# A change to a kernel

A Trainium2 kernel in raw Bass. Each change is traced through the code before it is run; then its result is given, and at the end why.

## The inputs

From the reference program:

~~~python
kernel_name = 'mk_cond_resid_d2_seqx_r2_6c9119'
~~~

The reference program's inputs, by name, type and shape:

~~~text
x: float32 [8, 1024, 512]
cond_1024: float32 [8, 512]
L0_cond_base_up: float32 [512, 512]
L0_cond_base_down: float32 [512, 512]
L0_cond_ln_gamma: float32 [512]
L0_cond_ln_beta: float32 [512]
L0_cond_W1: float32 [512, 512]
L0_cond_bias1: float32 [512]
L0_cond_W2: float32 [512, 16384]
L0_cond_bias2: float32 [16384]
L1_cond_Wx: float32 [512, 2048]
L1_cond_Wh: float32 [512, 2048]
L1_cond_b: float32 [2048]
~~~

## The kernel

This version passes the check below. Parts that the changes do not touch are left out, as marked.

~~~python
from contextlib import ExitStack
import concourse.bass as bass
from concourse import mybir
ALU = mybir.AluOpType
ACT = mybir.ActivationFunctionType
F32 = mybir.dt.float32
F16 = mybir.dt.float16
U32 = mybir.dt.uint32
AX_X = mybir.AxisListType.X
RMAX = bass.bass_isa.ReduceOp.max
P = 128
LN_EPS = 1e-5
H_SCALE = 2.0 ** 15
W_TOP = 2.0 ** 14
MAX_FLOOR = 2.0 ** -40
EXPONENT_BITS = 0x7F800000
def lowrank_mixer_then_lstm(nc, x, cond, base_up, base_down, ln_gamma, ln_beta, W1, bias1,
                            W2, bias2, Wx, Wh, b, out):
    NB, T, D = x.shape
    KC = D // P
    G = Wh.shape[1] // D
    R = W2.shape[1] // D // 4
    NG4 = G * D
    TB = 32
    NBLK = T // TB
    NCB = G * KC
    TOK = NB * TB
    TT = TOK // P
    BPT = NB // TT
    WCH = W2.shape[1] // 512
    DBL = 512 // R
    BR = NB * R
    assert (NB, KC, G, R, NCB, TT) == (8, 4, 4, 8, 16, 2) and D == 512
    adapt_dram = nc.dram_tensor("adapt_scratch", [WCH, NB, R, DBL], F32).ap()
    def lanes(w):
        return [w[P * q:P * (q + 1), :].rearrange("(B p) n -> p B n", p=32) for q in range(KC)]
    def in_lanes(ap):
        return ap.rearrange("a (q B p) -> a q B p", q=KC, B=KC)
    def lane_view(ap):
        return ap.rearrange("a (B q p) -> a q B p", q=KC, B=KC)
    with ExitStack() as ctx:
        def sb(name, shape, dt):
            return ctx.enter_context(nc.sbuf_tensor(name, shape, dt))
        def sem(name):
            return ctx.enter_context(nc.semaphore(name))
        banks = [ctx.enter_context(nc.psum_tensor(f"bank{i}", [P, 512], F32)) for i in range(8)]
        pace = {e: sem(f"pace_{e}") for e in ("sp", "pool", "dve")}
# ... lines 48 to 64 left out
        arena = sb("arena", [P, 24200], F32)
        at = [0]
        def take(parts, *dims):
            n = 1
            for d in dims:
                n *= d
            v = arena[0:parts, at[0]:at[0] + n]
            at[0] += n
            if len(dims) == 1:
                return v
            names = "abcd"[:len(dims)]
            return v.rearrange(f"z ({' '.join(names)}) -> z {' '.join(names)}", **dict(zip(names[1:], dims[1:])))
# ... lines 77 to 134 left out
        with nc.Block() as block:
            @block.sync
            def _(sp):
                sp.dma_start(cond_sb, cond).then_inc(ld_cond, 16)
                sp.dma_start(gam, ln_gamma.partition_broadcast(NB)).then_inc(ld_small, 16)
                sp.dma_start(bet, ln_beta.partition_broadcast(NB)).then_inc(ld_small, 16)
                sp.dma_start(w1_sb, W1.rearrange("(c p) n -> p c n", p=P)).then_inc(ld_w1, 16)
                sp.dma_start(bup, base_up.rearrange("(c p) n -> p c n", p=P)).then_inc(ld_bup, 16)
                for q, rows in enumerate(lanes(Wh)):
                    sp.dma_start(wh32[32 * q:32 * q + 32], rows).then_inc(ld_wh, 16)
                for q, rows in enumerate(lanes(Wx)):
                    sp.dma_start(wx32[32 * q:32 * q + 32], rows).then_inc(ld_wx, 16)
                for q, rows in enumerate(lanes(base_down)):
                    sp.dma_start(based[32 * q:32 * q + 32], rows).then_inc(ld_based, 16)
                sp.wait_ge(ld_wx, 16 * KC)
                sp.wait_ge(ld_based, 16 * KC)
            @block.gpsimd
            def _(pool):
                nc.gpsimd.memset(ident[:], 0.0).then_inc(ident_zero, 1)
                pool.wait_ge(ident_zero, 1)
                nc.gpsimd.affine_select(out=ident[:], in_=ident[:], compare_op=ALU.not_equal, fill=1.0,
                                        base=0, pattern=[[-1, P]], channel_multiplier=1).then_inc(ident_ok, 1)
                nc.gpsimd.memset(own[:], 1.0).then_inc(own_step, 1)
                pool.wait_ge(own_step, 1)
                nc.gpsimd.affine_select(out=own[:], in_=own[:], compare_op=ALU.is_ge, fill=0.0, base=0,
                                        pattern=[[-R, NB], [0, TB]], channel_multiplier=1).then_inc(own_step, 1)
                pool.wait_ge(own_step, 2)
                nc.gpsimd.affine_select(out=own[:], in_=own[:], compare_op=ALU.is_ge, fill=0.0, base=R - 1,
                                        pattern=[[R, NB], [0, TB]], channel_multiplier=-1).then_inc(own_step, 1)
                with nc.allow_non_contiguous_dma("512 bias values, once"):
                    pool.dma_start(b1_sb, bias1.rearrange("(c p) -> p c", p=P)).then_inc(ld_bias, 16)
                bv = b.rearrange("(g q h c p) -> h c g q p", g=G, q=KC, h=2, c=2)
                for h in range(2):
                    for c in range(2):
                        pool.dma_start(brow[8 * h + c:8 * h + c + 7:2, :].rearrange("g (q p) -> g q p", q=KC),
                                       bv[h, c]).then_inc(ld_bias, 16)
                pool.wait_ge(wmax_ok, 5)
                nc.gpsimd.partition_all_reduce(wexp, winv, P, RMAX).then_inc(wmax_all, 1)
            @block.vector
            def _(dve):
                nc.vector.memset(banks[2][:], 0.0)
                nc.vector.memset(banks[3][:], 0.0).then_inc(h0_zero, 1)
                dve.wait_ge(ld_cond, 16)
                nc.vector.tensor_copy(lane_view(cond_l), in_lanes(cond_sb)).then_inc(cond_l_ok, 1)
                nc.vector.bn_stats(stats, cond_sb).then_inc(ln_step, 1)
                dve.wait_ge(ln_step, 1)
                nc.vector.bn_aggr(mv, stats).then_inc(ln_step, 1)
                dve.wait_ge(ln_step, 2)
                nc.vector.tensor_scalar(veps, mv[:, 1:2], LN_EPS, None, ALU.add).then_inc(ln_step, 1)
                dve.wait_ge(sdev_ok, 1)
                nc.vector.reciprocal(rstd, sdev).then_inc(ln_step, 1)
                dve.wait_ge(ln_step, 4)
                nc.vector.tensor_scalar(newt[:, 0:1], rstd, rstd, veps, ALU.mult, ALU.mult).then_inc(ln_step, 1)
                dve.wait_ge(ln_step, 5)
                nc.vector.tensor_scalar(newt[:, 1:2], newt[:, 0:1], -0.5, 1.5, ALU.mult, ALU.add).then_inc(ln_step, 1)
                dve.wait_ge(ln_step, 6)
                nc.vector.tensor_scalar(rstd, rstd, newt[:, 1:2], None, ALU.mult).then_inc(ln_step, 1)
                dve.wait_ge(ln_step, 7)
                nc.vector.tensor_scalar(cn, cond_sb, mv[:, 0:1], rstd, ALU.subtract, ALU.mult).then_inc(ln_step, 1)
                dve.wait_ge(ln_step, 8)
                dve.wait_ge(ld_small, 16 * 2)
                nc.vector.tensor_tensor(cn, cn, gam, ALU.mult).then_inc(ln_step, 1)
                dve.wait_ge(ln_step, 9)
                nc.vector.tensor_tensor(cn, cn, bet, ALU.add).then_inc(cn_ok, 1)
                dve.wait_ge(condT_ps, 1)
                nc.vector.tensor_copy(condT, banks[1][:, 0:KC * NB].rearrange("p (c n) -> p c n", c=KC)).then_inc(condT_ok, 1)
                dve.wait_ge(cT_ps, 1)
                nc.vector.tensor_copy(cT, banks[0][:, 0:KC * NB].rearrange("p (c n) -> p c n", c=KC)).then_inc(cT_ok, 1)
                for lc in range(KC):
                    dve.wait_ge(bup_ps, lc + 1)
                    nc.vector.tensor_scalar(lane_view(baseu[:, lc, :]), in_lanes(banks[4 + lc][:]), H_SCALE, None,
                                            ALU.mult).then_inc(bup_ok, 1)
                dve.wait_ge(ld_wh, 16 * KC)
                for kb in range(KC):
# ... lines 209 to 219 left out
                dve.wait_ge(ws_step, 3)
                nc.vector.tensor_scalar(w_scale[:], winv, W_TOP, None, ALU.mult).then_inc(ws_step, 1)
                nc.vector.tensor_scalar(w_scale_h[:], winv, 0.5 * W_TOP, None, ALU.mult).then_inc(ws_step, 1)
                nc.vector.tensor_scalar(z_units[:], winv, W_TOP * H_SCALE, None, ALU.mult).then_inc(ws_step, 1)
                nc.vector.tensor_scalar(gate_scale[:], wexp, 1.0 / (W_TOP * H_SCALE), None, ALU.mult).then_inc(ws_step, 1)
                dve.wait_ge(ws_step, 7)
                for kb in range(KC):
                    for lo, hi, sc in ((0, 3 * D, w_scale_h), (3 * D, 4 * D, w_scale)):
                        nc.vector.tensor_scalar(wh_hi[:, kb, lo:hi], wh32[:, kb, lo:hi], sc[:, 0:1], None,
                                                ALU.mult).then_inc(whi_ok, 1)
                for kb in range(KC):
                    dve.wait_ge(whi_ok, 2 * kb + 2)
                    for lo, hi, sc in ((0, 3 * D, w_scale_h), (3 * D, 4 * D, w_scale)):
                        nc.vector.scalar_tensor_tensor(out=wh_lo[:, kb, lo:hi], in0=wh32[:, kb, lo:hi], scalar=sc[:, 0:1],
                                                       in1=wh_hi[:, kb, lo:hi], op0=ALU.mult,
                                                       op1=ALU.subtract).then_inc(wlo_ok, 1)
                nc.vector.tensor_scalar(bias_z[:], banks[1][:, 64:64 + NCB], z_units[:, 0:1], None,
                                        ALU.mult).then_inc(bz_ok, 1)
                dve.wait_ge(bz_ok, 1)
                for half in range(2):
                    nc.vector.tensor_scalar(bias_z[:, 8 * half:8 * half + 6], bias_z[:, 8 * half:8 * half + 6], 0.5, None,
                                            ALU.mult).then_inc(bz_ok, 1)
                dve.wait_ge(h0_ps, 1)
                for half in range(2):
                    nc.vector.transpose(h0_t[:, half].rearrange("p a b -> p (a b)"), banks[2 + half][:, 0:256]).then_inc(h0_tr, 1)
                dve.wait_ge(h0_tr, 2)
                for half in range(2):
                    nc.vector.tensor_scalar(h0_z[:, 8 * half:8 * half + 6, :], h0_t[:, half, 0:6, 0:NB], z_units[:, 0:1], 0.5,
                                            ALU.mult, ALU.mult).then_inc(h0_ok, 1)
                    nc.vector.tensor_scalar(h0_z[:, 8 * half + 6:8 * half + 8, :], h0_t[:, half, 6:8, 0:NB],
                                            z_units[:, 0:1], None, ALU.mult).then_inc(h0_ok, 1)
            @block.scalar
            def _(act):
                act.wait_ge(ln_step, 3)
                nc.scalar.activation(sdev, veps, ACT.Sqrt).then_inc(sdev_ok, 1)
                act.wait_ge(ld_bias, 16 * 5)
                for i in range(KC):
                    act.wait_ge(hid_ps, i + 1)
                    nc.scalar.activation(hidT[:, i, :], banks[0][:, 64 + i * NB:64 + (i + 1) * NB], ACT.Gelu,
                                         bias=b1_sb[:, i:i + 1]).then_inc(hid_ok, 1)
                act.wait_ge(ld_wx, 16 * KC)
                for kb in range(KC):
                    for g in range(G):
                        for half in range(2):
                            cb = 8 * half + 2 * g
                            src = wx32[:, kb, g * D:(g + 1) * D].rearrange("p (q h c l) -> p h c q l", q=KC, h=2, c=2)
                            nc.scalar.activation(wx_l[:, kb, cb:cb + 2, :].rearrange("p c (q l) -> p c q l", q=KC),
                                                 src[:, half], ACT.Copy, scale=0.5 if g < 3 else 1.0).then_inc(wx_ok, 1)
            @block.tensor
            def _(pe):
# ... lines 270 to 273 left out
                pe.wait_ge(ld_bias, 16 * 5)
                nc.tensor.transpose(banks[1][:, 64:64 + NCB], brow, ident[0:NCB, 0:NCB]).then_inc(condT_ps, 1)
                pe.wait_ge(ld_bup, 16)
                for lc in range(KC):
# ... lines 278 to 306 left out
        NW = 4
# ... lines 308 to 316 left out
        with nc.Block() as block:
            @block.sync
            def _(sp):
                for i in range(NW):
                    sp.dma_start(w2_sb[i], w2_v[i]).then_inc(ld_w2[i], 16)
                    sp.dma_start(b2_sb[i], bias2_v[i].partition_broadcast(NB)).then_inc(ld_w2[i], 16)
                with sp.Fori(1, WCH // NW) as r:
                    for i in range(NW):
                        sp.wait_ge(ad_ok, (r - 1) * NW + (i + 1))
                        sp.sem_inc(pace["sp"], 1)
                        sp.dma_start(w2_sb[i], w2_v[bass.ds(r * NW + i, 1)].rearrange("a p c n -> p (a c) n")).then_inc(ld_w2[i], 16)
                        sp.dma_start(b2_sb[i], bias2_v[bass.ds(r * NW + i, 1), :].rearrange("a n -> (a n)").partition_broadcast(NB)
                                     ).then_inc(ld_w2[i], 16)
            @block.tensor
            def _(pe):
                def turn(r, first):
                    for i in range(NW):
                        pe.wait_ge(ld_w2[i], r * 32 + 32)
                        if i == 0 and not first:
                            pe.wait_ge(ad_ok, r * NW)
                        for c in range(KC):
                            mm = nc.tensor.matmul(banks[i][0:NB, :], hidT[:, c, :], w2_sb[i][:, c, :],
                                                  start=(c == 0), stop=(c == KC - 1))
                        mm.then_inc(ad_ps, 1)
                turn(0, True)
                with pe.Fori(1, WCH // NW) as r:
                    turn(r, False)
            @block.vector
            def _(dve):
                def turn(r, first):
                    for i in range(NW):
                        dve.wait_ge(ad_ps, r * NW + (i + 1))
                        if not first:
                            dve.wait_ge(st_ad[i], r * 16)
                        nc.vector.tensor_tensor(ad_sb[i].rearrange("b r d -> b d r"),
                                                banks[i][0:NB, :].rearrange("b (d r) -> b d r", r=R),
                                                b2_sb[i].rearrange("b (d r) -> b d r", r=R), ALU.add).then_inc(ad_ok, 1)
                turn(0, True)
                with dve.Fori(1, WCH // NW) as r:
                    turn(r, False)
            @block.scalar
            def _(act):
                with act.Fori(0, WCH // NW) as r:
                    for i in range(NW):
                        act.wait_ge(ad_ok, r * NW + (i + 1))
                        act.dma_start(adapt_dram[bass.ds(r * NW + i, 1)].rearrange("a b r d -> (a b) r d"),
                                      ad_sb[i]).then_inc(st_ad[i], 16)
                for i in range(NW):
                    act.wait_ge(st_ad[i], 16 * WCH // NW)
        at[0] = 0
        a2_t = take(BR, D)
# ... lines 368 to 374 left out
        with nc.Block() as block:
            @block.sync
            def _(sp):
                ad_v = adapt_dram.rearrange("(j q h) b r (c p) -> j h c (b r) q p", j=4, q=KC, c=2)
                for j, dst in ((1, b1_t), (3, b2_t[:])):
                    sp.dma_start(dst.rearrange("r (w d) -> r w d", d=DBL),
                                 adapt_dram[8 * j:8 * j + 8].rearrange("w b r d -> (b r) w d")).then_inc(ld_nat, 16)
                for j, dst in ((2, a2_t), (0, a1_raw)):
                    for B in range(KC):
                        sp.dma_start(dst[:, B * P:(B + 1) * P].rearrange("r (q p) -> r q p", q=KC),
                                     ad_v[j, B // 2, B % 2]).then_inc(ld_lane, 16)
                sp.wait_ge(ld_nat, 32)
                sp.wait_ge(ld_lane, 16 * 2 * KC)
            @block.tensor
            def _(pe):
                pe.wait_ge(ld_nat, 32)
                pe.wait_ge(ld_lane, 16 * 2 * KC)
                for k in range(KC):
                    mm = nc.tensor.transpose(banks[0][:, k * BR:(k + 1) * BR], a2_t[:, k * P:(k + 1) * P], ident[0:BR, 0:BR])
                mm.then_inc(fac_ps, 1)
                for k in range(KC):
                    mm = nc.tensor.transpose(banks[1][:, k * BR:(k + 1) * BR], b1_t[:, k * P:(k + 1) * P], ident[0:BR, 0:BR])
                mm.then_inc(fac_ps, 1)
            @block.vector
            def _(dve):
                for i, dst in enumerate((a2_c, b1_c)):
                    dve.wait_ge(fac_ps, i + 1)
                    nc.vector.tensor_copy(dst[:], banks[i][:, 0:KC * BR].rearrange("p (k r) -> p k r", k=KC)).then_inc(fac_ok, 1)
                dve.wait_ge(ld_lane, 16 * 2 * KC)
                nc.vector.tensor_scalar(a1_t[:], a1_raw, H_SCALE, None, ALU.mult).then_inc(a1_ok, 1)
        at[0] = 0
        XS = 4
        xz = take(P, NCB, NB, 2 * TB)
        x2s = take(P, XS * KC, TOK)
        hs = take(P, KC, NB, 2 * TB)
        xn = take(P, TT, D)
        xl = take(P, TT, D)
        xT = take(P, KC, TOK)
        midT = take(P, KC, TOK)
        um = take(BR, NB, TB)
        vm = take(BR, NB, TB)
        y_t = take(P, P)
        y_n = [take(P, D) for _ in range(TT)]
        h_st = sb("h_st", [P, 2, KC, 2 * NB], F16)
        zt = [sb(f"zt{i}", [P, 8, 32], F32) for i in range(2)]
        u = [sb(f"u{i}", [P, 8, NB], F32) for i in range(2)]
        z = [sb(f"z{i}", [P, 8, NB], F32) for i in range(2)]
        gt = [sb(f"gt{i}", [P, 8, NB], F32) for i in range(2)]
        os_ = [sb(f"os{i}", [P, 2, NB], F32) for i in range(2)]
        fc = [sb(f"fc{i}", [P, 2, NB], F32) for i in range(2)]
        ig = [sb(f"ig{i}", [P, 2, NB], F32) for i in range(2)]
        cell2 = [sb(f"cell2_{i}", [P, 2, NB], F32) for i in range(2)]
        tc = [sb(f"tc{i}", [P, 2, NB], F32) for i in range(2)]
        def pair(name):
            return [sem(f"{name}0"), sem(f"{name}1")]
        state_ok = sem("state_ok")
        z_ps = pair("z_ps")
        zt_ok = pair("zt_ok")
        u_ok = pair("u_ok")
        z_ok = pair("z_ok")
        gt_ok = pair("gt_ok")
        os_ok = pair("os_ok")
        ig_ok = pair("ig_ok")
        cell_ok = pair("cell_ok")
        tc_ok = pair("tc_ok")
        h32_ok = pair("h32_ok")
        h_ok = pair("h_ok")
        proj_ps = sem("proj_ps")
        proj_ok = sem("proj_ok")
        h0_in = sem("h0_in")
        ld_xn = sem("ld_xn")
        xl_ok = sem("xl_ok")
        xT_ps = sem("xT_ps")
        xT_ok = sem("xT_ok")
        um_ps = sem("um_ps")
        um_ok = sem("um_ok")
        mid_ps = sem("mid_ps")
        mid_ok = sem("mid_ok")
# ... lines 453 to 456 left out
        y_add = sem("y_add")
# ... lines 458 to 470 left out
        def mix_out(i):
            return mix_bank[i % 3]
        MID_AT, OUT_AT, MIX_END = 7, 20, 30
        TERMS = KC + 1
        def last_step(base, k):
            return base + (TERMS * k + TERMS - 1) // 2
        with nc.Block() as block:
            @block.sync
            def _(sp):
                def load_x(m):
                    for bt in range(NB):
                        sp.dma_start(xn[TB * (bt % BPT):TB * (bt % BPT + 1), bt // BPT, :],
                                     x_v[bass.ds(m & (NBLK - 1), 1), bt].rearrange("m t d -> (m t) d")).then_inc(ld_xn, 16)
                def store_y(n, tt):
                    sp.wait_ge(y_ok, n * (TT * KC) + (tt * KC + KC + 1))
                    sp.sem_inc(pace["sp"], 1)
                    for i in range(BPT):
                        sp.dma_start(out_v[bass.ds((n + NBLK - 1) & (NBLK - 1), 1), tt * BPT + i].rearrange(
                            "m t d -> (m t) d"), y_n[tt][TB * i:TB * (i + 1), :]).then_inc(st_y, 16)
                    sp.wait_ge(st_y, n * (16 * NB) + 16 * BPT * (tt + 1))
                    sp.sem_inc(y_free[tt], 1)
                load_x(0)
                for m in range(1, 4):
                    sp.wait_ge(xl_ok, TT * m)
                    load_x(m)
                for tt in range(TT):
                    sp.sem_inc(y_free[tt], 1)
                with sp.Fori(0, NBLK) as n:
                    store_y(n, 0)
                    sp.wait_ge(xl_ok, n * TT + TT * 4)
                    sp.sem_inc(pace["sp"], 1)
                    load_x(n + 4)
                    store_y(n, 1)
                for tt in range(TT):
                    store_y(NBLK, tt)
                sp.wait_ge(ld_xn, 16 * NB * (NBLK + 4))
                sp.wait_ge(st_y, 16 * NB * (NBLK + 1))
            @block.gpsimd
            def _(pool):
                def x_lanes(m):
                    pool.wait_ge(ld_xn, m * (16 * NB) + 16 * NB)
                    if not isinstance(m, int) or m > 0:
                        pool.wait_ge(xT_ps, m * KC)
                    pool.sem_inc(pace["pool"], 1)
                    for tt in range(TT):
                        nc.gpsimd.tensor_copy(lane_view(xl[:, tt, :]), in_lanes(xn[:, tt, :])).then_inc(xl_ok, 1)
                def y_sum(n, k):
                    tt, B = k // KC, k % KC
                    pool.wait_ge(y_ps, n * (TT * KC) + (k + 1))
                    nc.gpsimd.tensor_tensor(
                        y_t.rearrange("p (b t) -> p b t", t=TB),
                        hs_t[:, B * NB + tt * BPT:B * NB + (tt + 1) * BPT, bass.ds(((n + 1) & 1) * TB, TB)],
                        x2s_t[:, bass.ds(((n + 3) & (XS - 1)) * (KC * NB) + (B * NB + tt * BPT), BPT), :],
                        ALU.add).then_inc(y_add, 1)
                def h_complete(n):
                    pool.wait_ge(h_ok[0], n * TB + 1)
                    pool.wait_ge(h_ok[1], n * TB + 1)
                    pool.sem_inc(pace["pool"], 1)
                for m in range(3):
                    x_lanes(m)
                pool.wait_ge(state_ok, 7)
                with pool.Fori(0, NBLK) as n:
                    h_complete(n)
                    for k in range(TT * KC):
                        y_sum(n, k)
                        if k == KC:
                            x_lanes(n + 3)
                h_complete(NBLK)
                for k in range(TT * KC):
                    y_sum(NBLK, k)
            @block.tensor
            def _(pe):
                def mix(m, s):
                    if s < KC:
                        B = s
                        if B == 0:
                            pe.wait_ge(xl_ok, m * TT + TT)
                        if B < 3:
                            if not isinstance(m, int) or m > 0:
                                pe.wait_ge(x2_ok, m * KC)
                        else:
                            pe.wait_ge(xT_ok, m * KC + 1)
                        for tt in range(TT):
                            mm = nc.tensor.transpose(mix_out(B)[:, tt * P:(tt + 1) * P],
                                                     xl[:, tt, B * P:(B + 1) * P], ident[:])
                        mm.then_inc(xT_ps, 1)
                    if s in (5, 6):
                        pe.wait_ge(xT_ok, m * KC + KC)
                        for B in (2 * (s - 5), 2 * (s - 5) + 1):
                            mm = nc.tensor.matmul(mix_out(4)[0:BR, 0:TOK], a2_c[:, B, :], xT[:, B, :],
                                                  start=(B == 0), stop=(B == KC - 1))
                        if s == 6:
                            mm.then_inc(um_ps, 1)
                    if MID_AT <= s < MID_AT + TERMS * KC // 2:
                        for i in (2 * (s - MID_AT), 2 * (s - MID_AT) + 1):
                            lc, term = i // TERMS, i % TERMS
                            if term == 0 and lc == 2:
                                pe.wait_ge(um_ok, m + 1)
                            if term == 0 and lc == 3:
                                pe.wait_ge(mid_ok, m * KC + 1)
                            if term < KC:
                                mm = nc.tensor.matmul(mix_out(5 + lc)[:, 0:TOK], based[:, term, lc * P:(lc + 1) * P],
                                                      xT[:, term, :], start=(term == 0), stop=False)
                            else:
                                if lc == 0:
                                    pe.wait_ge(um_ok, m + 1)
                                nc.tensor.matmul(mix_out(5 + lc)[:, 0:TOK], b2_t[:, lc * P:(lc + 1) * P],
                                                 um.rearrange("p b t -> p (b t)"), start=False,
                                                 stop=True).then_inc(mid_ps, 1)
                    if s in (18, 19):
                        pe.wait_ge(mid_ok, m * KC + KC)
                        for lc in (2 * (s - 18), 2 * (s - 18) + 1):
                            mm = nc.tensor.matmul(mix_out(9)[0:BR, 0:TOK], b1_c[:, lc, :], midT[:, lc, :],
                                                  start=(lc == 0), stop=(lc == KC - 1))
                        if s == 19:
                            mm.then_inc(vm_ps, 1)
                    if OUT_AT <= s < OUT_AT + TERMS * KC // 2:
                        for i in (2 * (s - OUT_AT), 2 * (s - OUT_AT) + 1):
                            B, term = i // TERMS, i % TERMS
                            if term == 0 and B == 2:
                                pe.wait_ge(vm_ok, m + 1)
                            if term == 0 and B == 3:
                                pe.wait_ge(x2_ok, m * KC + 1)
                            if term < KC:
                                mm = nc.tensor.matmul(mix_out(10 + B)[:, 0:TOK], baseu[:, term, B * P:(B + 1) * P],
                                                      midT[:, term, :], start=(term == 0), stop=False)
                            else:
                                if B == 0:
                                    pe.wait_ge(vm_ok, m + 1)
                                nc.tensor.matmul(mix_out(10 + B)[:, 0:TOK], a1_t[:, B * P:(B + 1) * P],
                                                 vm.rearrange("p b t -> p (b t)"), start=False,
                                                 stop=True).then_inc(out_ps, 1)
                def project(m, s):
                    turn, kb = s // KC, s % KC
                    if kb == 0 and (turn > 0 or not isinstance(m, int) or m > 0):
                        pe.wait_ge(proj_ok, m * NCB + 2 * turn)
                    if s == 0:
                        pe.wait_ge(x2_ok, m * KC + KC)
# ... lines 609 to 615 left out
                def turn_y(n, k):
                    pe.wait_ge(y_add, n * (TT * KC) + (k + 1))
                    pe.wait_ge(y_ok, n * (TT * KC) + (k + 1))
                    nc.tensor.transpose(y_bank[:, 0:P], y_t, ident[:]).then_inc(y_ps, 1)
                def recur(parity, n_half, chunks, start=False, stop=False):
                    for kb in chunks:
                        for part in range(2):
                            for q in range(KC):
                                mm = nc.tensor.matmul(
                                    z_bank[n_half][32 * q:32 * q + 2 * NB, 0:256], h_st[:, parity, kb, :],
                                    wh_v[part][:, kb, :, q, 64 * n_half:64 * n_half + 64],
                                    start=(start and kb == chunks[0] and part == 0),
                                    stop=(stop and kb == chunks[-1] and part == 1), tile_position=(0, 32 * q))
                    return mm
# ... lines 630 to 633 left out
                for s in range(TB):
                    project(0, s)
                pe.wait_ge(state_ok, 7)
                with pe.Fori(0, NBLK) as n:
                    for s in range(TB):
# ... lines 639 to 642 left out
                        if s % KC == 1:
                            turn_y(n, s // KC)
                        pe.wait_ge(h_ok[0], t + 1)
                        recur(par, 0, (0, 1), start=True)
                        recur(par, 1, (0,), start=True)
                        pe.wait_ge(h_ok[1], t + 1)
                        recur(par, 0, (2, 3), stop=True).then_inc(z_ps[0], 1)
                        recur(par, 1, (1,))
                        recur(par, 1, (2, 3), stop=True).then_inc(z_ps[1], 1)
                for k in range(TT * KC):
                    turn_y(NBLK, k)
            @block.scalar
            def _(act):
                gate_s = act.alloc_register("gate_s")
                proj_s = act.alloc_register("proj_s")
                act.reg_load(gate_s, gate_scale[0:1, 0:1].bitcast(U32))
                act.reg_load(proj_s, w_scale[0:1, 0:1].bitcast(U32))
                def mix(m, s):
                    if s < KC:
                        act.wait_ge(xT_ps, m * KC + (s + 1))
                        nc.scalar.activation(xT[:, s, :], mix_out(s)[:, 0:TOK], ACT.Copy).then_inc(xT_ok, 1)
                    for lc in range(KC):
                        if s == last_step(MID_AT, lc):
                            act.wait_ge(mid_ps, m * KC + (lc + 1))
                            nc.scalar.activation(midT[:, lc, :], mix_out(5 + lc)[:, 0:TOK], ACT.Gelu).then_inc(mid_ok, 1)
                def take_projection(m, turn):
                    for i in range(2):
                        cb = 2 * turn + i
                        act.wait_ge(proj_ps, m * NCB + (cb + 1))
                        nc.scalar.activation(xz[:, cb, :, bass.ds((m & 1) * TB, TB)],
                                             proj_bank[i][:, 0:TOK].rearrange("p (b t) -> p b t", t=TB), ACT.Identity,
                                             bias=bias_z[:, cb:cb + 1], scale=proj_s).then_inc(proj_ok, 1)
                def take_y(n, k):
                    tt, B = k // KC, k % KC
                    act.wait_ge(y_ps, n * (TT * KC) + (k + 2))
                    if B == 0:
                        act.wait_ge(y_free[tt], n + 1)
                    nc.scalar.activation(lane_view(y_n[tt])[:, :, B, :] if False else
                                         y_n[tt].rearrange("a (q B p) -> a B q p", q=KC, B=KC)[:, B],
                                         y_bank[:, 0:P].rearrange("a (q p) -> a q p", q=KC), ACT.Copy,
                                         scale=1.0 / H_SCALE).then_inc(y_ok, 1)
                act.sem_inc(y_ok, 1)
                for m in range(2):
                    for s in range(MIX_END):
                        mix(m, s)
                for turn in range(TB // KC):
                    take_projection(0, turn)
                with act.Fori(0, NBLK) as n:
                    for s in range(TB):
                        t = n * TB + s
                        mix(n + 2, s)
                        if s % KC == KC - 1:
                            take_projection(n + 1, s // KC)
                        if s % KC == 1:
                            take_y(n, s // KC)
                        for half in range(2):
                            act.wait_ge(z_ok[half], t + 1)
                            nc.scalar.activation(gt[half][:], z[half][:], ACT.Tanh, scale=gate_s).then_inc(gt_ok[half], 1)
                            act.wait_ge(gt_ok[half], t + 1)
                            nc.scalar.activation(os_[half][:], gt[half][:, 4:6, :], ACT.Copy, bias=0.5 * H_SCALE,
                                                 scale=0.5 * H_SCALE).then_inc(os_ok[half], 1)
                            act.wait_ge(cell_ok[half], t + 1)
                            nc.scalar.activation(tc[half][:], cell2[half][:], ACT.Tanh, scale=0.5).then_inc(tc_ok[half], 1)
                for k in range(TT * KC):
                    take_y(NBLK, k)
            @block.vector
            def _(dve):
                def mix(m, s):
                    if s == 6:
                        dve.wait_ge(um_ps, m + 1)
                        nc.vector.tensor_tensor(um, mix_out(4)[0:BR, 0:TOK].rearrange("p (b t) -> p b t", t=TB), own[:],
                                                ALU.mult).then_inc(um_ok, 1)
                    if s == 19:
                        dve.wait_ge(vm_ps, m + 1)
                        nc.vector.tensor_tensor(vm, mix_out(9)[0:BR, 0:TOK].rearrange("p (b t) -> p b t", t=TB), own[:],
                                                ALU.mult).then_inc(vm_ok, 1)
                    for B in range(KC):
                        if s == last_step(OUT_AT, B):
                            dve.wait_ge(out_ps, m * KC + (B + 1))
                            nc.vector.scalar_tensor_tensor(
                                out=x2s[:, bass.ds((m & (XS - 1)) * KC + B, 1), :].rearrange("p a t -> p (a t)"),
                                in0=xT[:, B, :], scalar=2.0 * H_SCALE, in1=mix_out(10 + B)[:, 0:TOK], op0=ALU.mult,
                                op1=ALU.add).then_inc(x2_ok, 1)
                def to_lanes(half, t):
                    dve.wait_ge(z_ps[half], t + 1)
                    nc.vector.transpose(zt[half][:].rearrange("p a b -> p (a b)"),
                                        z_bank[half][:, 0:256]).then_inc(zt_ok[half], 1)
                def add_projection(half, pos, t):
                    dve.wait_ge(zt_ok[half], t + 1)
                    nc.vector.tensor_tensor(u[half][:], zt[half][:, :, 0:NB],
                                            xz[:, 8 * half:8 * half + 8, :, bass.ds(pos, 1)].rearrange(
                                                "p a b t -> p a (b t)"), ALU.add).then_inc(u_ok[half], 1)
                def add_low(half, t):
                    dve.wait_ge(u_ok[half], t + 1)
                    nc.vector.tensor_tensor(z[half][:], zt[half][:, :, NB:2 * NB], u[half][:],
                                            ALU.add).then_inc(z_ok[half], 1)
                def cell_parts(half, t):
                    dve.wait_ge(gt_ok[half], t + 1)
                    nc.vector.scalar_tensor_tensor(out=fc[half][:], in0=gt[half][:, 2:4, :], scalar=1.0,
                                                   in1=cell2[half][:], op0=ALU.add, op1=ALU.mult)
                    nc.vector.scalar_tensor_tensor(out=ig[half][:], in0=gt[half][:, 0:2, :], scalar=1.0,
                                                   in1=gt[half][:, 6:8, :], op0=ALU.add,
                                                   op1=ALU.mult).then_inc(ig_ok[half], 1)
                def new_cell(half, t):
                    dve.wait_ge(ig_ok[half], t + 1)
                    nc.vector.scalar_tensor_tensor(out=cell2[half][:], in0=fc[half][:], scalar=0.5, in1=ig[half][:],
                                                   op0=ALU.mult, op1=ALU.add).then_inc(cell_ok[half], 1)
                def h32(half, pos):
                    return hs[:, 2 * half:2 * half + 2, :, bass.ds(pos, 1)].rearrange("p c b t -> p c (b t)")
                def new_h(half, nxt, pos, t):
                    dve.wait_ge(os_ok[half], t + 1)
                    dve.wait_ge(tc_ok[half], t + 1)
                    nc.vector.tensor_tensor(h_st[:, nxt, 2 * half:2 * half + 2, 0:NB], os_[half][:], tc[half][:], ALU.mult)
                    nc.vector.tensor_tensor(h32(half, pos), os_[half][:], tc[half][:], ALU.mult).then_inc(h32_ok[half], 1)
                def h_rest(half, nxt, pos, t):
                    ch = slice(2 * half, 2 * half + 2)
                    dve.wait_ge(h32_ok[half], t + 1)
                    nc.vector.tensor_tensor(h_st[:, nxt, ch, NB:2 * NB], h32(half, pos), h_st[:, nxt, ch, 0:NB],
                                            ALU.subtract).then_inc(h_ok[half], 1)
                nc.vector.memset(h_st[:], 0.0).then_inc(state_ok, 1)
                for half in range(2):
                    nc.vector.memset(z_bank[half][:], 0.0).then_inc(state_ok, 1)
                nc.vector.memset(x2s[:, (XS - 1) * KC:XS * KC, :], 0.0).then_inc(state_ok, 1)
                nc.vector.memset(hs, 0.0).then_inc(state_ok, 1)
                for half in range(2):
                    nc.vector.memset(cell2[half][:], 0.0).then_inc(state_ok, 1)
                dve.wait_ge(state_ok, 7)
                for half in range(2):
                    dve.sem_inc(h_ok[half], 1)
                for m in range(2):
                    for s in range(MIX_END):
                        mix(m, s)
                dve.wait_ge(proj_ok, NCB)
                nc.vector.tensor_tensor(xz[:, :, :, 0], xz[:, :, :, 0], h0_z[:], ALU.add).then_inc(h0_in, 1)
                dve.wait_ge(h0_in, 1)
                with dve.Fori(0, NBLK) as n:
                    for s in range(TB):
                        t = n * TB + s
                        pos = (n & 1) * TB + s
                        nxt = 1 - (s & 1)
                        mix(n + 2, s)
                        if s == 0:
                            dve.wait_ge(proj_ok, n * NCB + NCB)
                        to_lanes(0, t)
                        add_projection(0, pos, t)
                        add_low(0, t)
                        to_lanes(1, t)
                        cell_parts(0, t)
                        add_projection(1, pos, t)
                        new_cell(0, t)
                        add_low(1, t)
                        new_h(0, nxt, pos, t)
                        h_rest(0, nxt, pos, t)
                        cell_parts(1, t)
                        new_cell(1, t)
                        new_h(1, nxt, pos, t)
                        h_rest(1, nxt, pos, t)
_INS = ['x', 'cond_1024', 'L0_cond_base_up', 'L0_cond_base_down', 'L0_cond_ln_gamma', 'L0_cond_ln_beta',
        'L0_cond_W1', 'L0_cond_bias1', 'L0_cond_W2', 'L0_cond_bias2', 'L1_cond_Wx', 'L1_cond_Wh', 'L1_cond_b']
_OUTS = [((8, 1024, 512), 'float32')]
def kernel(**inputs):
    import numpy as _np
    import concourse.bacc as _bacc
    from concourse import mybir as _mybir
    from concourse.bass_utils import run_bass_kernel_spmd as _run
    nc = _bacc.Bacc("TRN2", target_bir_lowering=False, num_devices=1)
    arrays, args = {}, []
    for name in _INS:
        a = _np.ascontiguousarray(inputs[name])
        arrays[f"in_{name}_dram"] = a
        args.append(nc.dram_tensor(f"in_{name}_dram", a.shape, _mybir.dt.from_np(a.dtype), kind="ExternalInput").ap())
    for i, (shape, dtype) in enumerate(_OUTS):
        dt = _mybir.dt.from_np(_np.dtype(dtype))
        args.append(nc.dram_tensor(f"out_{i}_dram", shape, dt, kind="ExternalOutput").ap())
# ... lines 817 to 821 left out
~~~

## The check

Each version is built for the chip and then run in the instruction-level simulator with its race detector on. The run must end, and the outputs must be finite and agree with the reference within bounds. A version can fail by a data race, a semaphore race, a deadlock, NaN or inf, wrong values, a read of memory that it has not written, or a refusal by the build. The simulator fills memory that was never written with NaN and refuses most reads of bytes that still belong to an earlier tile.

## Change 1, to the kernel above

~~~diff
--- before.py
+++ after.py
@@ -419,11 +419,12 @@
         zt = [sb(f"zt{i}", [P, 8, 32], F32) for i in range(2)]
         u = [sb(f"u{i}", [P, 8, NB], F32) for i in range(2)]
         z = [sb(f"z{i}", [P, 8, NB], F32) for i in range(2)]
-        gt = [sb(f"gt{i}", [P, 8, NB], F32) for i in range(2)]
+        gt = [sb(f"gt{i}", [P, 10, NB], F32) for i in range(2)]
         os_ = [sb(f"os{i}", [P, 2, NB], F32) for i in range(2)]
-        fc = [sb(f"fc{i}", [P, 2, NB], F32) for i in range(2)]
-        ig = [sb(f"ig{i}", [P, 2, NB], F32) for i in range(2)]
-        cell2 = [sb(f"cell2_{i}", [P, 2, NB], F32) for i in range(2)]
+        parts = [sb(f"parts{i}", [P, 4, NB], F32) for i in range(2)]
+        cell2 = [g[:, 8:10, :] for g in gt]
+        xc = sb("xc", [P, NCB, NB], F32)
+        hc = sb("hc", [P, 2, KC, NB], F32)
         tc = [sb(f"tc{i}", [P, 2, NB], F32) for i in range(2)]
         def pair(name):
             return [sem(f"{name}0"), sem(f"{name}1")]
@@ -433,8 +434,9 @@
         u_ok = pair("u_ok")
         z_ok = pair("z_ok")
         gt_ok = pair("gt_ok")
-        os_ok = pair("os_ok")
-        ig_ok = pair("ig_ok")
+        parts_ok = pair("parts_ok")
+        xc_ok = sem("xc_ok")
+        hs_ok = sem("hs_ok")
         cell_ok = pair("cell_ok")
         tc_ok = pair("tc_ok")
         h32_ok = pair("h32_ok")
@@ -507,35 +509,41 @@
                 sp.wait_ge(st_y, 16 * NB * (NBLK + 1))
             @block.gpsimd
             def _(pool):
-                def x_lanes(m):
-                    pool.wait_ge(ld_xn, m * (16 * NB) + 16 * NB)
-                    if not isinstance(m, int) or m > 0:
-                        pool.wait_ge(xT_ps, m * KC)
-                    pool.sem_inc(pace["pool"], 1)
-                    for tt in range(TT):
-                        nc.gpsimd.tensor_copy(lane_view(xl[:, tt, :]), in_lanes(xn[:, tt, :])).then_inc(xl_ok, 1)
+                def x_lane(m, tt):
+                    if tt == 0:
+                        pool.wait_ge(ld_xn, m * (16 * NB) + 16 * NB)
+                        if not isinstance(m, int) or m > 0:
+                            pool.wait_ge(xT_ps, m * KC)
+                        pool.sem_inc(pace["pool"], 1)
+                    nc.gpsimd.tensor_copy(lane_view(xl[:, tt, :]), in_lanes(xn[:, tt, :])).then_inc(xl_ok, 1)
                 def y_sum(n, k):
                     tt, B = k // KC, k % KC
+                    if k == 0:
+                        pool.wait_ge(hs_ok, n * TB + 2)
                     pool.wait_ge(y_ps, n * (TT * KC) + (k + 1))
                     nc.gpsimd.tensor_tensor(
                         y_t.rearrange("p (b t) -> p b t", t=TB),
                         hs_t[:, B * NB + tt * BPT:B * NB + (tt + 1) * BPT, bass.ds(((n + 1) & 1) * TB, TB)],
                         x2s_t[:, bass.ds(((n + 3) & (XS - 1)) * (KC * NB) + (B * NB + tt * BPT), BPT), :],
                         ALU.add).then_inc(y_add, 1)
-                def h_complete(n):
-                    pool.wait_ge(h_ok[0], n * TB + 1)
-                    pool.wait_ge(h_ok[1], n * TB + 1)
+                def keep_h(s, pos, t):
+                    pool.wait_ge(h32_ok[0], t + 1)
+                    pool.wait_ge(h32_ok[1], t + 1)
                     pool.sem_inc(pace["pool"], 1)
+                    nc.gpsimd.tensor_copy(hs[:, :, :, bass.ds(pos, 1)].rearrange("p c b t -> p c (b t)"),
+                                          hc[:, s & 1]).then_inc(hs_ok, 1)
                 for m in range(3):
-                    x_lanes(m)
+                    for tt in range(TT):
+                        x_lane(m, tt)
                 pool.wait_ge(state_ok, 7)
+                pool.sem_inc(hs_ok, 2)
                 with pool.Fori(0, NBLK) as n:
-                    h_complete(n)
-                    for k in range(TT * KC):
-                        y_sum(n, k)
-                        if k == KC:
-                            x_lanes(n + 3)
-                h_complete(NBLK)
+                    for s in range(TB):
+                        if s % KC == 0:
+                            y_sum(n, s // KC)
+                        if s % KC == 2 and s // KC in (1, 3):
+                            x_lane(n + 3, s // (2 * KC))
+                        keep_h(s, (n & 1) * TB + s, n * TB + s)
                 for k in range(TT * KC):
                     y_sum(NBLK, k)
             @block.tensor
@@ -672,13 +680,15 @@
                         nc.scalar.activation(xz[:, cb, :, bass.ds((m & 1) * TB, TB)],
                                              proj_bank[i][:, 0:TOK].rearrange("p (b t) -> p b t", t=TB), ACT.Identity,
                                              bias=bias_z[:, cb:cb + 1], scale=proj_s).then_inc(proj_ok, 1)
+                def xz_step(pos):
+                    nc.scalar.activation(xc[:], xz[:, :, :, bass.ds(pos, 1)].rearrange("p a b t -> p a (b t)"),
+                                         ACT.Copy).then_inc(xc_ok, 1)
                 def take_y(n, k):
                     tt, B = k // KC, k % KC
                     act.wait_ge(y_ps, n * (TT * KC) + (k + 2))
                     if B == 0:
                         act.wait_ge(y_free[tt], n + 1)
-                    nc.scalar.activation(lane_view(y_n[tt])[:, :, B, :] if False else
-                                         y_n[tt].rearrange("a (q B p) -> a B q p", q=KC, B=KC)[:, B],
+                    nc.scalar.activation(y_n[tt].rearrange("a (q B p) -> a B q p", q=KC, B=KC)[:, B],
                                          y_bank[:, 0:P].rearrange("a (q p) -> a q p", q=KC), ACT.Copy,
                                          scale=1.0 / H_SCALE).then_inc(y_ok, 1)
                 act.sem_inc(y_ok, 1)
@@ -690,6 +700,11 @@
                 with act.Fori(0, NBLK) as n:
                     for s in range(TB):
                         t = n * TB + s
+                        if s > 0:
+                            xz_step((n & 1) * TB + s)
+                        else:
+                            act.wait_ge(h0_in, 1)
+                            xz_step((n & 1) * TB)
                         mix(n + 2, s)
                         if s % KC == KC - 1:
                             take_projection(n + 1, s // KC)
@@ -697,12 +712,12 @@
                             take_y(n, s // KC)
                         for half in range(2):
                             act.wait_ge(z_ok[half], t + 1)
-                            nc.scalar.activation(gt[half][:], z[half][:], ACT.Tanh, scale=gate_s).then_inc(gt_ok[half], 1)
+                            nc.scalar.activation(gt[half][:, 0:8, :], z[half][:], ACT.Tanh, scale=gate_s).then_inc(gt_ok[half], 1)
                             act.wait_ge(gt_ok[half], t + 1)
                             nc.scalar.activation(os_[half][:], gt[half][:, 4:6, :], ACT.Copy, bias=0.5 * H_SCALE,
-                                                 scale=0.5 * H_SCALE).then_inc(os_ok[half], 1)
+                                                 scale=0.5 * H_SCALE)
                             act.wait_ge(cell_ok[half], t + 1)
-                            nc.scalar.activation(tc[half][:], cell2[half][:], ACT.Tanh, scale=0.5).then_inc(tc_ok[half], 1)
+                            nc.scalar.activation(tc[half][:], cell2[half], ACT.Tanh, scale=0.5).then_inc(tc_ok[half], 1)
                 for k in range(TT * KC):
                     take_y(NBLK, k)
             @block.vector
@@ -727,45 +742,42 @@
                     dve.wait_ge(z_ps[half], t + 1)
                     nc.vector.transpose(zt[half][:].rearrange("p a b -> p (a b)"),
                                         z_bank[half][:, 0:256]).then_inc(zt_ok[half], 1)
-                def add_projection(half, pos, t):
+                def add_projection(half, t):
                     dve.wait_ge(zt_ok[half], t + 1)
                     nc.vector.tensor_tensor(u[half][:], zt[half][:, :, 0:NB],
-                                            xz[:, 8 * half:8 * half + 8, :, bass.ds(pos, 1)].rearrange(
-                                                "p a b t -> p a (b t)"), ALU.add).then_inc(u_ok[half], 1)
+                                            xc[:, 8 * half:8 * half + 8, :], ALU.add).then_inc(u_ok[half], 1)
                 def add_low(half, t):
                     dve.wait_ge(u_ok[half], t + 1)
                     nc.vector.tensor_tensor(z[half][:], zt[half][:, :, NB:2 * NB], u[half][:],
                                             ALU.add).then_inc(z_ok[half], 1)
                 def cell_parts(half, t):
                     dve.wait_ge(gt_ok[half], t + 1)
-                    nc.vector.scalar_tensor_tensor(out=fc[half][:], in0=gt[half][:, 2:4, :], scalar=1.0,
-                                                   in1=cell2[half][:], op0=ALU.add, op1=ALU.mult)
-                    nc.vector.scalar_tensor_tensor(out=ig[half][:], in0=gt[half][:, 0:2, :], scalar=1.0,
-                                                   in1=gt[half][:, 6:8, :], op0=ALU.add,
-                                                   op1=ALU.mult).then_inc(ig_ok[half], 1)
+                    nc.vector.scalar_tensor_tensor(out=parts[half][:], in0=gt[half][:, 0:4, :], scalar=1.0,
+                                                   in1=gt[half][:, 6:10, :], op0=ALU.add,
+                                                   op1=ALU.mult).then_inc(parts_ok[half], 1)
                 def new_cell(half, t):
-                    dve.wait_ge(ig_ok[half], t + 1)
-                    nc.vector.scalar_tensor_tensor(out=cell2[half][:], in0=fc[half][:], scalar=0.5, in1=ig[half][:],
-                                                   op0=ALU.mult, op1=ALU.add).then_inc(cell_ok[half], 1)
-                def h32(half, pos):
-                    return hs[:, 2 * half:2 * half + 2, :, bass.ds(pos, 1)].rearrange("p c b t -> p c (b t)")
-                def new_h(half, nxt, pos, t):
-                    dve.wait_ge(os_ok[half], t + 1)
+                    dve.wait_ge(parts_ok[half], t + 1)
+                    nc.vector.scalar_tensor_tensor(out=cell2[half], in0=parts[half][:, 2:4, :], scalar=0.5,
+                                                   in1=parts[half][:, 0:2, :], op0=ALU.mult,
+                                                   op1=ALU.add).then_inc(cell_ok[half], 1)
+                def new_h(half, par, t):
+                    ch = slice(2 * half, 2 * half + 2)
                     dve.wait_ge(tc_ok[half], t + 1)
-                    nc.vector.tensor_tensor(h_st[:, nxt, 2 * half:2 * half + 2, 0:NB], os_[half][:], tc[half][:], ALU.mult)
-                    nc.vector.tensor_tensor(h32(half, pos), os_[half][:], tc[half][:], ALU.mult).then_inc(h32_ok[half], 1)
-                def h_rest(half, nxt, pos, t):
+                    nc.vector.tensor_tensor(h_st[:, 1 - par, ch, 0:NB], os_[half][:], tc[half][:], ALU.mult)
+                    nc.vector.tensor_tensor(hc[:, par, ch, :], os_[half][:], tc[half][:],
+                                            ALU.mult).then_inc(h32_ok[half], 1)
+                def h_rest(half, par, t):
                     ch = slice(2 * half, 2 * half + 2)
                     dve.wait_ge(h32_ok[half], t + 1)
-                    nc.vector.tensor_tensor(h_st[:, nxt, ch, NB:2 * NB], h32(half, pos), h_st[:, nxt, ch, 0:NB],
-                                            ALU.subtract).then_inc(h_ok[half], 1)
+                    nc.vector.tensor_tensor(h_st[:, 1 - par, ch, NB:2 * NB], hc[:, par, ch, :],
+                                            h_st[:, 1 - par, ch, 0:NB], ALU.subtract).then_inc(h_ok[half], 1)
                 nc.vector.memset(h_st[:], 0.0).then_inc(state_ok, 1)
                 for half in range(2):
                     nc.vector.memset(z_bank[half][:], 0.0).then_inc(state_ok, 1)
                 nc.vector.memset(x2s[:, (XS - 1) * KC:XS * KC, :], 0.0).then_inc(state_ok, 1)
                 nc.vector.memset(hs, 0.0).then_inc(state_ok, 1)
                 for half in range(2):
-                    nc.vector.memset(cell2[half][:], 0.0).then_inc(state_ok, 1)
+                    nc.vector.memset(cell2[half], 0.0).then_inc(state_ok, 1)
                 dve.wait_ge(state_ok, 7)
                 for half in range(2):
                     dve.sem_inc(h_ok[half], 1)
@@ -774,29 +786,27 @@
                         mix(m, s)
                 dve.wait_ge(proj_ok, NCB)
                 nc.vector.tensor_tensor(xz[:, :, :, 0], xz[:, :, :, 0], h0_z[:], ALU.add).then_inc(h0_in, 1)
-                dve.wait_ge(h0_in, 1)
                 with dve.Fori(0, NBLK) as n:
                     for s in range(TB):
                         t = n * TB + s
-                        pos = (n & 1) * TB + s
-                        nxt = 1 - (s & 1)
+                        par = s & 1
                         mix(n + 2, s)
-                        if s == 0:
-                            dve.wait_ge(proj_ok, n * NCB + NCB)
+                        dve.wait_ge(xc_ok, t + 1)
+                        dve.wait_ge(hs_ok, t + 1)
                         to_lanes(0, t)
-                        add_projection(0, pos, t)
+                        add_projection(0, t)
                         add_low(0, t)
                         to_lanes(1, t)
                         cell_parts(0, t)
-                        add_projection(1, pos, t)
+                        add_projection(1, t)
                         new_cell(0, t)
                         add_low(1, t)
-                        new_h(0, nxt, pos, t)
-                        h_rest(0, nxt, pos, t)
+                        new_h(0, par, t)
+                        h_rest(0, par, t)
                         cell_parts(1, t)
                         new_cell(1, t)
-                        new_h(1, nxt, pos, t)
-                        h_rest(1, nxt, pos, t)
+                        new_h(1, par, t)
+                        h_rest(1, par, t)
 _INS = ['x', 'cond_1024', 'L0_cond_base_up', 'L0_cond_base_down', 'L0_cond_ln_gamma', 'L0_cond_ln_beta',
         'L0_cond_W1', 'L0_cond_bias1', 'L0_cond_W2', 'L0_cond_bias2', 'L1_cond_Wx', 'L1_cond_Wh', 'L1_cond_b']
 _OUTS = [((8, 1024, 512), 'float32')]
~~~

### Trace

1. Hunks in order.
- Allocation: `gt` grows to `[P, 10, NB]`; `fc`, `ig` become one `parts` `[P, 4, NB]`; `cell2` becomes `g[:, 8:10, :]`; new `xc` and a two-slot `hc`.
- Semaphores: `os_ok`, `ig_ok` go; `parts_ok`, `xc_ok`, `hs_ok` come.
- Pool: `x_lanes` is split into `x_lane(m, tt)`; `h_complete` goes; `keep_h` copies `hc` into `hs` each step; `y_sum` is spread over s = 0, 4, ..., 28.
- ACT: `xz_step` copies one column of `xz` into `xc`; the tanh writes `gt[:, 0:8]`; the `os_` write loses its increment; a dead `if False` arm goes.
- DVE: `add_projection` reads `xc`; `cell_parts` is one instruction; `new_h` writes `hc`; the waits on `os_ok` and `h0_in` and the wait on `proj_ok` inside the loop go; waits on `xc_ok` and `hs_ok` come.

2. Space and shapes. `xc` adds 16·8·4 = 512 bytes and `hc` 2·4·8·4 = 256; the other changes cancel (fc plus ig = parts, cell2 moves into gt). The growth is 768 bytes per partition. Semaphores: four removed, four added.

3. Does the merged cell arithmetic keep its pairing? `in0=gt[half][:, 0:4, :]` with `in1=gt[half][:, 6:10, :]` gives rows 0:2 = (1+gt[0:2])·gt[6:8], the old `ig`, and rows 2:4 = (1+gt[2:4])·gt[8:10], the old `fc`, since gt[8:10] is the cell. `new_cell` takes 0.5·parts[2:4] + parts[0:2], as before. All operands are SBUF on the same partitions, shape [P,4,8] in `cell_parts` and [P,2,8] in `new_cell`.

4. Who initialises and orders the cell inside `gt`? `nc.vector.memset(cell2[half], 0.0)` writes rows 8:10. The increments of `state_ok` remain 1+2+1+1+2 = 7, matching the waits for 7. ACT's tanh covers rows 0:8 only, so it leaves the cell alone. At step t+1 `cell_parts` reads the cell written at t: DVE has waited `tc_ok` ≥ t+1 in `new_h`, and ACT posts that after `act.wait_ge(cell_ok[half], t + 1)`. `new_cell` overwriting rows 8:10 after `cell_parts` read them is held by `parts_ok`. ACT's earlier read of the cell ends before `tc_ok`. `parts` is reused only after the same chain.

5. Is `os_` still complete when DVE reads it? ACT issues the `os_` write, then waits `cell_ok`, then issues the tanh that increments `tc_ok`. DVE waits only `tc_ok`. The Trainium skill's PSUM page calls the ScalarE queue strict FIFO, and updates attached to engine instructions fire on completion; the later activation's increment therefore stands behind the `os_` write. For overwriting at t+1, ACT waits `z_ok` ≥ t+2, posted by DVE after `new_h(t)` in its own FIFO and after `h32_ok` was waited on. It closes.

6. `xc` is a single buffer. Can ACT overwrite it too early? ACT enters step t+1 having waited `z_ok[1]` ≥ t+1. `add_low(1, t)` posts it after `dve.wait_ge(u_ok[half], t + 1)`, so both reads of `xc` (half 0 earlier, half 1) are finished. For the read after write, DVE waits `xc_ok` ≥ t+1; ACT posts one per step: 1 at t=0, 33 at n=1 s=0, 1024 at the last.

7. `xz_step` reads `xz` that ACT itself wrote; does anything hold the read? For n=0 ACT waits `h0_in` ≥ 1. DVE posts that after `proj_ok` ≥ 16, so all 16 projections of block 0 and the `h0_z` addition are in. At n=1 s=0 the newest writes are columns 14 and 15 by `take_projection(1, 7)` at s=31 of n=0. After them ACT issued the step's tanh and waited its `gt_ok`, a completion behind them in FIFO. So the data has landed. Slots: block n reads slot n&1 while `take_projection(n + 1, ...)` writes the other; overwriting begins a block later, past the `xc_ok`/`z_ok` chain. The dropped `proj_ok` wait guarded only DVE's read of `xz`, which is gone, and likewise the dropped `h0_in` wait.

8. `hc` and `hs_ok` counts. `pool.sem_inc(hs_ok, 2)` precedes the loop. DVE at t waits for t+1: t=0 needs 1 and t=1 needs 2, both from the seed; t=2 needs 3, so `keep_h` of step 0 is done before slot 0 is rewritten; at t=1023 it needs 1024 = 2 + 1022, through step 1021, the slot's prior reader. `keep_h` waits both `h32_ok` halves ≥ t+1, so its source is written. Could the seed and an engine increment meet one wait in different orders? `keep_h(0)` waits on `h32_ok`, which DVE posts only after the seed satisfied its first `hs_ok` wait; ordered. `h_rest` reads `hc` after `h32_ok`, in the slot just written.

9. `hs` and `y_sum`. At n, k=0 the wait is `hs_ok` ≥ 32n+2: 2 at n=0 and 34 at n=1 (32 copies done), 1026 at the tail. It covers all of the block that is read, slot (n+1)&1. The Trainium skill warns that consecutive Pool instructions do not order the Q7 cores, and here a semaphore wait stands anyway. At n=0 slot 1 is the memset, behind `state_ok`. `keep_h` writes slot n&1 while `y_sum` reads the other. Slot reuse: `y_sum(n,7)` at s=28 posts `y_add`, PE waits it in `turn_y` at s=29, and the next block's `h32_ok` lies behind PE's matmuls. For `x2s`, the slot (n-1)&3 was finished by DVE blocks earlier, and Pool's `h32_ok` waits cover that; at n=0 it is the memset slot. Its rewriting by `mix(n+3)` in block n+1 is likewise behind s=29.

10. Does interleaving create a cycle? Pool at s=4 runs after `keep_h(3)`, needing DVE step 3 and `y_ps` from PE at s=1. PE at s=5 needs that `y_add`; DVE step 4 needs `keep_h(2)` only. At s=0 Pool needs `hs_ok` from its own earlier copies and `y_ps` from s=29 of the prior block. PE's s=1 needs `y_sum(n,0)`, which does not need step 0. ACT posts `xc_ok` first in each step, before anything that waits on DVE of that step. No cycle in the printed lines.

11. `x_lane`: s=6 gives tt 6//8 = 0, s=14 gives 14//8 = 1; both halves once. At tt=0 `xT_ps` ≥ 4(n+3) means all transposes of block n+2 are done, for both halves, and `ld_xn` covers all eight loads. SP waits `xl_ok` ≥ 2n+8, reached at s=14, after `store_y(n,0)` whose last piece comes at s=13. `take_y` at s=17 needs `y_free[1]` from the previous block's store, which SP passed earlier. PE's `xl` for n+3 is ready before the next block. PE's mix call inside its loop and the `y_ps` seed are in left-out lines; ACT's `mix(n + 2, s)` and the unchanged counts are consistent with them.

12. Operand legality. `xz_step` is an ACT Copy of [P,16,8], SBUF to SBUF, with a register offset; `keep_h` is a Pool copy between SBUF tensors, [P,4,8] each. No Pool operand is in PSUM. The seed of 2 is a sequencer increment; the Trainium skill's overview says compute semaphores step by 1, which leaves slight doubt about an explicit amount, though `sem_inc` takes one.

13. Weighing: no fault found. The riskiest new access is the ACT read of `xz` at a block's start without a `proj_ok` wait, closed by `act.wait_ge(gt_ok[half], t + 1)` of the step before and by `h0_in` for block 0; next is `hc` reuse, closed by `dve.wait_ge(hs_ok, t + 1)`. The forecast is a pass.

Verdict before the run: it passes the check (chance of passing: 88 in 100).

### Result

The version passed the check.

## Why change 1 passed

A near version failed with a data race:

~~~text
RaceCondition: Single-core race (core 0)
READ(arena) without proper synchronization with prior op WRITE(arena) which is Pool instruction #65, but this READ is only synchronized with Pool instructions through #64.
Prior Instruction I-1363 :  PL TensorCopy out=[dt.float32@arena_set:R[Pool_tmp_1368][[24200, 128], [64, 32]]] in=[dt.float32@hc_set:[[64, 128], [1, 32]]]  update:S[hs_ok]++1
Current Instruction I-814 :  PL TensorTensor out=[dt.float32@arena_set+18944:[[24200, 128], [1, 128]]] in=[dt.float32@arena_set:R[Pool_tmp_825][[24200, 128], [64, 4], [1, 32]], dt.float32@arena_set:R[Pool_tmp_839][[24200, 128], [1, 128]]] op=AluOpType.add  update:S[y_add]++1
~~~

From that version to this one:

~~~diff
--- before.py
+++ after.py
@@ -519,4 +519,6 @@
                 def y_sum(n, k):
                     tt, B = k // KC, k % KC
+                    if k == 0:
+                        pool.wait_ge(hs_ok, n * TB + 2)
                     pool.wait_ge(y_ps, n * (TT * KC) + (k + 1))
                     nc.gpsimd.tensor_tensor(
~~~

The fragile place is the new path into `hs`. `keep_h` makes Pool write `hs` once per step, and Pool also reads it in `y_sum`, so the copy and the add sit on one queue. At s=0 of a block, `y_sum(n, 0)` reads the slot of the block before, whose last column was copied by the Pool instruction just ahead.

What keeps it right is `pool.wait_ge(hs_ok, n * TB + 2)` under `if k == 0`. With the seed of 2 it needs all 32n copies: 34 at n=1, 1026 in the tail.

The near version lacks those two lines. Its message names a Pool TensorCopy from `hc_set` (`keep_h`, update `hs_ok`) and a Pool TensorTensor writing `arena_set+18944`, which is `y_t` (8192+4096+2048+4·1024+2·256). The read is synchronised only through #64, the write is #65. Its source `hc_set` carries no offset, so it is slot 0 of `hc`, an even step, and not the step-31 copy, which reads slot 1. It is likely the step-30 copy against the next block's k=0: `keep_h` of step 31 waits on `h32_ok`, and DVE's `hs_ok` wait of that step covers copies only through step 29. The message does not print s or k.

The rule comes from the message: program order on Pool does not order the pair. The Trainium skill warns of partitions that a different Q7 core wrote. Here both operands start at partition 0, so each core reads its own 16 partitions, and harm on a chip is not shown (not run).

The trace in hindsight. The forecast was right. Step 9 decided it: it named the `hs_ok` wait, recounted 2, 34 and 1026, and cited the Pool warning. Step 13 ranks the `xz` read and `hc` reuse highest, while the near run shows that loss of the `hs` wait fails; loss of the other waits was not run. The result settles step 12's doubt on `pool.sem_inc(hs_ok, 2)` for this build and simulator, and step 5's FIFO argument for the dropped `os_ok` for the checker, not the chip. Step 11 rests partly on left-out PE lines.

To carry over. When a change moves a buffer's writes onto the Pool queue that also reads it, check that a semaphore wait on the last write stands before the first read, with the count recomputed including any seed.
